# A change to a kernel

A Trainium2 kernel in Tile. Each change is traced through the code before it is run; then its result is given, and at the end why.

## The inputs

From the reference program:

~~~python
kernel_name = 'mk_adj_seq_d2_adj_512_4fa527'
~~~

The reference program's inputs, by name, type and shape:

~~~text
x: float32 [2708, 512]
adj: int32 [2708, 2708]
L0_gnn_Wq: float32 [512, 512]
L0_gnn_bq: float32 [512]
L0_gnn_Wk: float32 [512, 512]
L0_gnn_bk: float32 [512]
L0_gnn_Wv: float32 [512, 512]
L0_gnn_bv: float32 [512]
L0_gnn_Wo: float32 [512, 512]
L0_gnn_bo: float32 [512]
L0_gnn_W1: float32 [2048, 512]
L0_gnn_b1: float32 [2048]
L0_gnn_W2: float32 [512, 2048]
L0_gnn_b2: float32 [512]
L0_gnn_ln1_g: float32 [512]
L0_gnn_ln1_b: float32 [512]
L0_gnn_ln2_g: float32 [512]
L0_gnn_ln2_b: float32 [512]
L1_gnn_Wq: float32 [512, 512]
L1_gnn_bq: float32 [512]
L1_gnn_Wk: float32 [512, 512]
L1_gnn_bk: float32 [512]
L1_gnn_Wv: float32 [512, 512]
L1_gnn_bv: float32 [512]
L1_gnn_Wo: float32 [512, 512]
L1_gnn_bo: float32 [512]
L1_gnn_W1: float32 [2048, 512]
L1_gnn_b1: float32 [2048]
L1_gnn_W2: float32 [512, 2048]
L1_gnn_b2: float32 [512]
L1_gnn_ln1_g: float32 [512]
L1_gnn_ln1_b: float32 [512]
L1_gnn_ln2_g: float32 [512]
L1_gnn_ln2_b: float32 [512]
~~~

## The kernel

This version passes the check below. Parts that the changes do not touch are left out, as marked.

~~~python
from contextlib import ExitStack
import concourse.bass as bass
import concourse.tile as tile
from concourse import mybir
from concourse.masks import make_identity
from concourse._compat import with_exitstack
F32 = mybir.dt.float32
I32 = mybir.dt.int32
U16 = mybir.dt.uint16
BF16 = mybir.dt.bfloat16
AF = mybir.ActivationFunctionType
ALU = mybir.AluOpType
AX = mybir.AxisListType
PSUM = bass.MemoryType.PSUM
DRAM = bass.MemoryType.DRAM
P = 128
DM = 512
NH = 8
DK = DM // NH
FF = 2048
NC = DM // P
NP = NH // 2
NFC = FF // P
TB = 512
KB = 512
EPS = 1e-5
# ... lines 27 to 29 left out
LIST = 24
SEG = 247
# ... lines 32 to 35 left out
LAG = 3
# ... lines 37 to 39 left out
XB, XBS = 256, 11
# ... lines 41 to 58 left out
def by_rows(ctx: ExitStack, tc: tile.TileContext, x, xT, adj, layers, out):
    nc = tc.nc
    N = x.shape[0]
    NT = (N + P - 1) // P
    NKB = (N + KB - 1) // KB
    blocks = [(b, min(TB, N - b)) for b in range(0, N, TB)]
    const = ctx.enter_context(tc.tile_pool(name="const", bufs=1))
    big = ctx.enter_context(tc.tile_pool(name="big", bufs=1))
    dram = ctx.enter_context(tc.tile_pool(name="dram", bufs=1, space=DRAM))
    ident = const.tile([P, P], F32, name="ident")
    make_identity(nc, ident)
    mhalf = const.tile([P, 1], F32, name="mhalf")
# ... lines 71 to 77 left out
    def spread(pool, vec, name):
        t = pool.tile([P, DM], F32, name=name)
        nc.sync.dma_start(out=t, in_=vec.to_broadcast([P, DM]))
        return t
    def project(w, srcT):
        kT = big.tile([P, NP, N], F32, tag="kT", name="kT")
        v = big.tile([P, NT, DM], F32, tag="v", name="v")
        with tc.tile_pool(name="pw", bufs=1) as pw, tc.tile_pool(
            name="px", bufs=3
        ) as px, tc.tile_pool(name="pp", bufs=4, space=PSUM) as pp:
# ... lines 88 to 147 left out
    def attend(kT, v):
        with tc.tile_pool(name="aq", bufs=2) as aq, tc.tile_pool(
            name="am", bufs=2
        ) as am, tc.tile_pool(name="asc", bufs=4) as asc, tc.tile_pool(
            name="apt", bufs=6
        ) as apt, tc.tile_pool(name="asm", bufs=4) as asm, tc.tile_pool(
            name="ps_s", bufs=2, space=PSUM
        ) as ps_s, tc.tile_pool(name="ps_t", bufs=2, space=PSUM) as ps_t, tc.tile_pool(
# ... lines 156 to 202 left out
                nm = asm.tile([P, 2], F32, tag="nm", name="nm")
# ... lines 204 to 222 left out
                def flip(g):
                    pts = []
                    n = min(4, NT - g)
                    for a in range(2):
                        tp = ps_t.tile([P, 4, P], F32, tag="tp", name="tp")
                        for i in range(n):
                            nc.tensor.transpose(
                                tp[:, i, :r],
                                s[a][:r, (g + i) * P : (g + i + 1) * P],
                                ident[:r, :r],
                            )
                        pt = apt.tile([P, 4, P], F32, tag="pt", name="pt")
                        if a == 0:
                            nc.vector.tensor_copy(pt[:, :n, :r], tp[:, :n, :r])
                        else:
                            nc.scalar.copy(pt[:, :n, :r], tp[:, :n, :r])
                        pts.append(pt)
                    return g, n, pts
# ... lines 241 to 270 left out
            def finish(t, j, s, rb, ct):
                weigh(t, j, s, rb, ct)
                if j == NP - 1:
                    q0, r = t * P, min(P, N - t * P)
                    nc.sync.dma_start(out=chunked(cT_d)[:, :, q0 : q0 + r], in_=ct[:, :, :r])
# ... lines 276 to 287 left out
    def feed_forward(w, src, dst, dstT):
        w1 = big.tile([P, NC, FF], F32, tag="kT", name="w1")
        w2 = big.tile([P, NFC, DM], F32, tag="v", name="w2")
        with tc.tile_pool(name="fw", bufs=1) as fw, tc.tile_pool(
            name="fx", bufs=2
        ) as fx, tc.tile_pool(name="fh", bufs=NFC) as fh, tc.tile_pool(
            name="fs", bufs=4
        ) as fs, tc.tile_pool(name="ps_o", bufs=2, space=PSUM) as ps_o, tc.tile_pool(
            name="ps_t", bufs=2, space=PSUM
        ) as ps_t, tc.tile_pool(name="ps_f", bufs=3, space=PSUM) as ps_f:
# ... lines 298 to 326 left out
            e2 = spread(fw, w["ln2_b"], "e2")
            def norm(z, r, gain, shift):
                st = fs.tile([P, 6], F32, tag="st", name="st")
                nc.vector.bn_stats(st[:r], z[:r])
                mv = fs.tile([P, 2], F32, tag="mv", name="mv")
                nc.vector.bn_aggr(mv[:r], st[:r])
                va = fs.tile([P, 1], F32, tag="va", name="va")
                nc.vector.tensor_scalar(va[:r], mv[:r, 1:2], EPS, None, ALU.add)
                rd = fs.tile([P, 1], F32, tag="rd", name="rd")
                nc.gpsimd.tensor_tensor(rd[:r], va[:r], mhalf[:r], ALU.pow)
                nc.vector.tensor_scalar(
                    z[:r], z[:r], mv[:r, 0:1], rd[:r], ALU.subtract, ALU.mult
                )
                nc.vector.tensor_tensor(z[:r], z[:r], gain[:r], ALU.mult)
                nc.vector.tensor_tensor(z[:r], z[:r], shift[:r], ALU.add)
            def flip(z, r, to, t0):
                tp = ps_t.tile([P, NC, P], F32, tag="tp", name="tp")
                for c in range(NC):
                    nc.tensor.transpose(tp[:, c, :r], z[:r, c * P : (c + 1) * P], ident[:r, :r])
                nc.scalar.copy(to[:, :, t0 : t0 + r], tp[:, :, :r])
            def after_attention(i):
                b, bw = blocks[i]
                cg, xs = inputs.pop(i)
                hs = []
# ... lines 351 to 366 left out
            def turn(i, hs):
                b, bw = blocks[i]
                hT = fx.tile([P, NC, TB], F32, tag="hT", name="hT")
# ... lines 370 to 391 left out
            def finish(i, hs, fts):
                b, bw = blocks[i]
                oT = None
                if dstT is not None:
                    oT = fx.tile([P, NC, TB], F32, tag="cg", name="oT")
                for n, t0 in enumerate(range(0, bw, P)):
                    r = min(P, bw - t0)
                    ps = ps_o.tile([P, DM], F32, tag="po", name="po")
                    for f in range(NFC):
                        nc.tensor.matmul(
                            ps[:r],
                            fts[f][:, t0 : t0 + r],
                            w2[:, f, :],
                            start=(f == 0),
                            stop=(f == NFC - 1),
                        )
                    z = fs.tile([P, DM], F32, tag="z", name="z", bufs=3)
                    nc.vector.tensor_tensor(z[:r], ps[:r], hs[n][:r], ALU.add)
                    norm(z, r, g2, e2)
                    nc.sync.dma_start(out=dst[b + t0 : b + t0 + r, :], in_=z[:r])
                    if oT is not None:
                        flip(z, r, oT, t0)
                if oT is not None:
                    nc.sync.dma_start(out=chunked(dstT)[:, :, b : b + bw], in_=oT[:, :, :bw])
            hs = after_attention(0)
            hT = turn(0, hs)
            for i in range(len(blocks)):
                more = i + 1 < len(blocks)
# ... lines 420 to 423 left out
                if more:
                    hT = turn(i + 1, hs_next)
                finish(i, hs, fts)
                if more:
                    hs = hs_next
    for n, w in enumerate(layers):
        last = n == len(layers) - 1
# ... lines 431 to 434 left out
def by_edges(ctx: ExitStack, tc: tile.TileContext, x, xT, adj, layers, out, redo):
    nc = tc.nc
    N = x.shape[0]
    NT = (N + P - 1) // P
    LW = N - (NT - 1) * P
    NL = len(layers)
# ... lines 441 to 449 left out
    const = ctx.enter_context(tc.tile_pool(name="const", bufs=1))
    dram = ctx.enter_context(tc.tile_pool(name="dram", bufs=1, space=DRAM))
    wts = ctx.enter_context(tc.tile_pool(name="wts", bufs=1))
    rows = ctx.enter_context(tc.tile_pool(name="rows", bufs=1))
    small = ctx.enter_context(tc.tile_pool(name="small", bufs=4))
    dn = ctx.enter_context(tc.tile_pool(name="dn", bufs=2))
    ps_a = ctx.enter_context(tc.tile_pool(name="ps_a", bufs=1, space=PSUM))
    stage = ctx.enter_context(ExitStack())
    ps_f = ps = ps_s = None
    def places_of_psum(n, more=False):
# ... lines 460 to 462 left out
        ps = stage.enter_context(tc.tile_pool(name="ps", bufs=n, space=PSUM))
# ... lines 464 to 469 left out
    at = None
    ident = const.tile([P, P], F32, name="ident")
# ... lines 472 to 474 left out
    pr = ps.tile([P, DM], F32, tag="g", name="pr")
    for _ in range(WARM):
        nc.tensor.matmul(pr[:, :P], ones, ones, start=True, stop=True)
    mhalf = const.tile([P, 1], F32, name="mhalf")
# ... lines 479 to 483 left out
    ident_i = const.tile([P, NT], I32, name="ident_i")
# ... lines 485 to 490 left out
    xb_d = [None] + [dram.tile([N, DM], F32, name=f"xb_d{n}") for n in range(1, NL)]
# ... lines 492 to 495 left out
    def matrix(w, name, tag, by=None):
# ... lines 497 to 505 left out
    def row(w, name, tag=None):
# ... lines 507 to 509 left out
    def given_columns(w, by=nc.sync):
        cols = []
# ... lines 512 to 516 left out
    def lined(cols, by):
        pr = ps.tile([P, DM], F32, tag="g", name="pr")
        short = dn.tile([P, DM], F32, tag="row", name="short", bufs=3)
        for i, col in enumerate(cols):
# ... lines 521 to 529 left out
    def row_of(line, name, scale=None):
# ... lines 531 to 535 left out
    def project(xs, r, wm, name, other=False):
# ... lines 537 to 546 left out
    def rest(o, r):
        return [o[q * Q4 : q * Q4 + r] for q in range(1, 4)] if r <= Q4 else []
    def plus_rest(to, o, r, scale=None):
        for part in rest(o, r):
            if scale is None:
                nc.vector.tensor_tensor(to, part, to, ALU.add)
            else:
                nc.vector.scalar_tensor_tensor(to, part, scale, to, ALU.mult, ALU.add)
    def finish(steps):
        for _ in steps:
            pass
    def raw_columns(w, names, place):
        cols = []
        for i, name in enumerate(names):
# ... lines 561 to 567 stand in the diff
    def lists_of(pa):
        codes = [pa.tile([P, N], F32, tag=f"code{i}", name="code", bufs=1) for i in range(2)]
        def halves(code, kind, i):
# ... lines 571 to 580 left out
        nc.gpsimd.tensor_copy(diag, ident)
        parts = [(m, min(SEG, N - m)) for m in range(0, N, SEG)]
        eighth = pa.tile([P, NT, len(parts)], F32, tag="eighth", name="eighth", bufs=1)
# ... lines 584 to 607 left out
        by = pa.tile([P, LIST], F32, tag="by", name="by", bufs=1)
# ... lines 609 to 664 left out
        def counted():
# ... lines 666 to 683 left out
            b2, h2 = halved(before), halved(hot)
# ... lines 685 to 703 left out
            while step < LIST:
                nxt = pa.tile([P, LIST], F32, tag=f"run{k}", name=f"run{k}", bufs=1)
# ... lines 706 to 722 left out
        def ranked(hot, before, half):
            at = pa.tile([P, NT], F32, tag="at", name="at", bufs=1)
            for h in range(2):
                ts = slice(h * half, (h + 1) * half)
                pr = ps_a.tile([P, DM], F32, tag=f"a{h}", name="pr")
# ... lines 728 to 756 left out
            parts = []
            for h in range(2):
# ... lines 759 to 761 left out
                one = table[:, : half * P].rearrange("p (t c) -> p t c", c=P)
# ... lines 763 to 786 left out
        def inverted(parts):
            to = ps_a.tile([P, DM], F32, tag="a0", name="to")
# ... lines 789 to 807 left out
    def first(w, meanwhile):
        xg = []
        def load(by=nc.sync):
# ... lines 811 to 834 left out
        cols = given_columns(w, nc.scalar)
        wv = matrix(w, "Wv", "wv")
        pa = tc.tile_pool(name="pa", bufs=2)
        lists, counted, placing = lists_of(pa.__enter__())
        done, before = 0, None
# ... lines 840 to 878 left out
    def first_queries(bq, wq, parts, inverted, pa, tokens, last_keys, meanwhile):
# ... lines 880 to 896 left out
        for t in range(NT):
# ... lines 898 to 901 left out
            if t == 2:
# ... lines 903 to 905 left out
                at = ctx.enter_context(tc.tile_pool(name="at", bufs=2))
                for g in order[:3]:
                    own[g] = at.tile([P, DM], F32, tag="q", name="q", bufs=QB)
                to = dict(own)
# ... lines 910 to 940 left out
        xr = dn.tile([P, DM], F32, tag="row", name="xr", bufs=3)
        gather(xr[:r], x, ident_i[:r, g : g + 1])
        return xr
    def turned_own(g, xr):
        zT = dn.tile([P, NC, P], F32, tag="cT", name="zT", bufs=3)
# ... lines 946 to 952 left out
    def put(table, s, rows, group):
        move = nc.gpsimd.indirect_dma_start(
            out=table[:, :],
            out_offset=bass.IndirectOffsetOnAxis(ap=s, axis=0),
            in_=rows,
            in_offset=None,
            bounds_check=N - 1,
            oob_is_err=False,
        )
        tc.declare_no_dep(move.ins, group=group, reason="no two tokens have one place")
        tc.add_to_no_dep_group(group, move.ins)
        return move
# ... lines 965 to 982 left out
    def gather(to, table, s, most=N):
# ... lines 984 to 1005 left out
    class Tile:
        def __init__(self, g, q):
            self.g, self.r, self.q = g, size(g), q
            self.sc = at.tile([P, LIST, NH], F32, tag="sc", name="sc", bufs=2)
            self.p = at.tile([P, LIST, NH], F32, tag="p", name="p", bufs=2)
            self.acc = None
# ... lines 1012 to 1025 left out
        def weigh(self, kv, s0, c):
# ... lines 1027 to 1034 left out
            to = self.acc[:r] if s0 == 0 else kv[:r, :, DM:]
            for i in range(1, c):
                for h in range(NH):
                    hd = slice(h * DK, (h + 1) * DK)
                    nc.scalar.activation(
# ... lines 1040 to 1042 left out
                        scale=p[:r, s0 + i, h : h + 1],
# ... lines 1044 to 1054 left out
        def sums(self, peak):
# ... lines 1056 to 1069 left out
            su = small.tile([P, NH], F32, tag="su", name="su")
# ... lines 1071 to 1096 left out
    def loads(n):
        ready = []
        for g, s0, c in (chunk for g in order for chunk in chunks_of(g)):
            r = size(g)
            kv = rows_of_keys(n)
            for s in range(s0, s0 + c):
                load = gather(kv[:r, s - s0, :], kv_d[n], idx[:r, g, s : s + 1])
                for move in written[n]:
                    tc.add_manual_dep(
# ... lines 1106 to 1110 left out
                        reason="every row of keys is in its place",
                    )
                written[n].clear()
            ready.append(kv)
# ... lines 1115 to 1121 stand in the diff
        mv = small.tile([P, 2], F32, tag="mv", name="mv")
        nc.vector.bn_aggr(mv[:r], st[:r])
        va = small.tile([P, 1], F32, tag="va", name="va")
        nc.vector.tensor_scalar(va[:r], mv[:r, 1:2], EPS, None, ALU.add)
        rd = small.tile([P, 1], F32, tag="rd", name="rd")
        nc.gpsimd.tensor_tensor(rd[:r], va[:r], mhalf[:r], ALU.pow)
# ... lines 1128 to 1140 stand in the diff
            nc.tensor.transpose(tp[:, c, :r], z[:r, c * P : (c + 1) * P], ident[:r, :r])
        if shift is None:
            nc.scalar.copy(to, tp[:, :, :r])
            return
        for c in range(NC):
            nc.scalar.activation(
                to[:, c, :], tp[:, c, :r], AF.Identity, bias=shift[:, c : c + 1]
            )
    class Layer:
        def __init__(self, n, w):
            self.n, self.w, self.w1, self.w2, self.due = n, w, [], [], None
            self.apart, self.other = True, False
            self.stores = nc.sync
        def load_first(self):
            w = self.w
            self.wo = matrix(w, "Wo", "wo", nc.gpsimd if self.n == 0 else None)
            if self.n == 0:
                self.bo, place = row(w, "bo"), temp()
# ... lines 1159 to 1166 stand in the diff
            t = wts.tile([P, NC, 2 * P], F32, tag=f"w1_{j}", name="w1")
            by.dma_start(
                out=t, in_=chunked(self.w["W1"])[:, :, 2 * P * j : 2 * P * (j + 1)]
            )
            self.w1.append(t)
        def load_w2(self, j, by=nc.sync):
            t = wts.tile([P, 2, DM], F32, tag=f"w2_{j}", name="w2")
# ... lines 1174 to 1187 stand in the diff
            def sum_of(one, tag, other):
                t, u = row(w, one, tag), temp()
                nc.sync.dma_start(out=u, in_=other.to_broadcast([P, DM]))
                self.unsettled.append((t, u))
                return t
            if not part:
                self.e1b2 = sum_of("ln1_b", "e1b2", w["b2"])
                return
            self.g2 = row(w, "ln2_g")
            if self.n == NL - 1:
                self.e2 = row(w, "ln2_b", "e2")
            else:
                self.e2 = sum_of("ln2_b", "e2", layers[self.n + 1]["bo"])
        def load_next(self):
# ... lines 1202 to 1209 stand in the diff
                both = at.tile([P, SLOTS, DM], F32, tag="acc", name="zTs", bufs=2)
                places += [both[:, i] for i in range(SLOTS)]
            places += [at.tile([P, DM], F32, tag="cx", name="zTs", bufs=CXB) for _ in range(CXB)]
            places.append(temp())
            places = [place.rearrange("p (c t) -> p c t", c=NC) for place in places]
            for g, place in zip(tiles, places):
                nc.sync.dma_start(out=place, in_=zT_d[self.n][g])
            return list(zip(tiles, places))
        def two(self, tiles):
            both = dn.tile([P, 2, NC, P], F32, tag="hT", name="zTs", bufs=1)
# ... lines 1220 to 1222 left out
        def queries(self, tiles):
            zTs = []
            for i in range(len(tiles) + 1):
                while len(zTs) < min(i + 3, len(tiles)):
                    zT = dn.tile([P, NC, P], F32, tag="cT", name="zT", bufs=3)
# ... lines 1228 to 1234 left out
        def query(self, g, zT):
# ... lines 1236 to 1238 left out
            qs = dn.tile([P, DM], F32, tag="row", name="qs", bufs=3)
            nc.vector.scalar_tensor_tensor(
                qs[:r], q[:r], DK**-0.5, self.bq[:r], ALU.mult, ALU.add
            )
            plus_rest(qs[:r], q, r, DK**-0.5)
            self.kept()
            self.due = (g, qs)
        def kept(self):
            if self.due:
                g, qs = self.due
                r = size(g)
                self.stores.dma_start(out=q_d[self.n][g * P : g * P + r, :], in_=qs[:r])
            self.due = None
        def residuals(self, block):
            xbs = []
            for g in block:
                xb = dn.tile([P, DM], F32, tag="row", name="xb", bufs=3)
# ... lines 1256 to 1263 stand in the diff
                cT = dn.tile([P, NC, P], F32, tag="cT", name="cT", bufs=3)
                flip(cx, r, cT[:, :, :r], self.bv)
                cTs.append((g, r, cT))
            turn(block[0])
            xbs = xbs or self.residuals(block)
            yield
            if block == blocks[0]:
                turn(block[1])
                yield
            for i, xb in enumerate(xbs):
# ... lines 1274 to 1295 stand in the diff
            w = sum(size(g) for g in block)
            accs = [ps_a.tile([P, DM], F32, tag=f"a{i}", name=f"a{i}") for i in range(len(block))]
            fts = []
            apart = self.n == NL - 1 and block == blocks[-1]
            if apart:
                wide = [
                    at.tile([P, SLOTS, 2 * DM], F32, tag="kv", name="fts", bufs=KVB)
                    for _ in range(2)
                ]
                wide = [t.rearrange("p s (i w) -> p (s i) w", w=2 * P) for t in wide]
            def second(f, only=None, cols=slice(0, DM), to=None):
                c0 = 0
                for g, a in zip(block, accs):
                    a = a if to is None else to
                    r = size(g)
                    if only not in (None, g) or r <= Q4:
                        c0 += r
                        continue
                    nc.tensor.matmul(
                        a[:r, cols],
                        fts[f][:, c0 : c0 + r],
# ... lines 1317 to 1321 left out
            def quarters(f):
                c0 = 0
                for g, a in zip(block, accs):
# ... lines 1325 to 1334 left out
                    c0 += r
            for f in range(NFC):
                pf = ps_f.tile([P, DM], F32, tag="f", name="pf")
                for c in range(NC):
                    nc.tensor.matmul(
                        pf[:, :w],
                        self.w1[f // 2][:, c, f % 2 * P : f % 2 * P + P],
                        hT[:, c, :w],
# ... lines 1343 to 1345 left out
                if apart:
                    ft = wide[f // 8][:, f % 8, :]
                else:
                    ft = dn.tile([P, 2 * P], F32, tag="ft", name="ft", bufs=4)
                nc.scalar.activation(ft[:, :w], pf[:, :w], AF.Relu, bias=self.b1[:, f : f + 1])
                fts.append(ft)
                if f >= LAG and not apart:
                    second(f - LAG)
                if not apart and f % 4 == 3 and f < NFC - 1:
                    quarters(f)
                if apart and f % 4 == 0 and f:
                    quarters(f - 1)
                yield None
            if apart:
                for f in range(4):
                    second(f, block[1], slice(0, DM // 2))
                quarters(NFC - 1)
            for g in () if apart else block:
                for f in range(NFC - LAG, NFC):
                    second(f, g)
# ... lines 1366 to 1371 stand in the diff
                if apart and r > Q4:
                    st = small.tile([P, 2, 6], F32, tag="st2", name="st2", bufs=1)
                    for i in range(2):
                        cols = slice(i * DM // 2, (i + 1) * DM // 2)
                        if i:
                            a = ps_f.tile([P, DM], F32, tag="f", name="pf")
                        for f in range(0 if i else 4, NFC):
# ... lines 1379 to 1389 stand in the diff
        def prepared(self):
            place = wts.tile([P, NC, DM], F32, tag="wq", name="forms")
            place = place.rearrange("p c n -> p (c n)")
            W = 2 * P
            self.slots = [place[:, i * W : (i + 1) * W] for i in range(3)]
            sums = place[:, 3 * W : 6 * W].rearrange("p (two s t) -> p two s t", two=2, t=P)
            self.sums = [sums[:, i] for i in range(2)]
            self.other_slots = [place[:, i * W : (i + 1) * W] for i in range(3, 6)]
            self.more_fts = [place[:, i * W : (i + 1) * W] for i in (6, 7)]
# ... lines 1399 to 1417 left out
                j, i = n // 3 % (NFC // 2 - 1), (2, 0, 1)[n % 3]
                nc.sync.dma_start(out=self.slots[i], in_=form_d[j, i])
                self.asked += 1
        def feed_forward_by_seven(self, k, block, hs, hT):
            J, W = NFC // 2 - 1, 2 * P
            L, R = slice(0, W), slice(W, DM)
            a0, a1 = (ps_a.tile([P, DM], F32, tag=f"a{i}", name=f"a{i}") for i in range(2))
            c0, c1 = (ps_s.tile([P, DM], F32, tag=f"c{i}", name=f"c{i}") for i in range(2))
            fts = []
            base = 3 * J * (k - FORMED - 1)
            def sums(j):
                f0, f1 = fts[2 * j], fts[2 * j + 1]
                s = self.sums[j % 2]
                nc.vector.tensor_tensor(s[:, 0], f1[:, P:], f0[:, P:], ALU.add)
                nc.vector.tensor_tensor(f0[:, P:], f0[:, :P], f0[:, P:], ALU.subtract)
                nc.vector.tensor_tensor(s[:, 1], s[:, 0], f0[:, :P], ALU.subtract)
                nc.vector.tensor_tensor(s[:, 2], f1[:, :P], s[:, 1], ALU.subtract)
            def products(j):
                f0, f1, w, s = fts[2 * j], fts[2 * j + 1], self.w2[j], self.sums[j % 2]
                t2, t3, t4 = self.slots
                first, last = j == 0, j == J - 1
                for to, left, right, start, stop in (
                    (a1[:, L], f1[:, P:], t4, first, last),
                    (c0[:, R], s[:, 1], t2, first, False),
                    (c1[:, L], f0[:, P:], t3, first, False),
                    (c0[:, L], f0[:, :P], w[:, 0, L], False, last),
                    (a0[:, L], f1[:, :P], w[:, 1, L], first, False),
                    (c1[:, R], s[:, 0], w[:, 0, R], False, last),
                    (a0[:, R], s[:, 2], w[:, 1, R], False, last),
                ):
                    nc.tensor.matmul(to, left, right, start=start, stop=stop)
# ... lines 1449 to 1477 left out
            for cols in (L, R):
                for i in range(2):
                    f, w = 2 * J + i, self.w2[J]
                    nc.tensor.matmul(
                        a1[:, cols],
                        fts[f][:, P:],
                        w[:, i, cols],
# ... lines 1485 to 1488 left out
            zA, zB = hs
            u2 = dn.tile([P, W], F32, tag="ft", name="u2", bufs=4)
            u34 = dn.tile([P, DM], F32, tag="row", name="u34", bufs=3)
# ... lines 1492 to 1495 left out
            nc.scalar.copy(u2, c0[:, L])
            nc.vector.tensor_tensor(zA[:, L], u2, zA[:, L], ALU.add)
# ... lines 1498 to 1511 stand in the diff
            zTs = []
            def turn(i):
                g, z = block[i], zs[i]
                r = size(g)
# ... lines 1516 to 1522 stand in the diff
                turn(1)
            yield
            for i, (g, z) in enumerate(zip(block, zs)):
                r, zT = size(g), zTs[i]
                kv = kvs[:, i, :]
                k = project(lambda c: zT[:, c, :r], r, self.kv[0], "k")
                nc.vector.tensor_tensor(kv[:r, :DM], k[:r], self.bk[:r], ALU.add)
                plus_rest(kv[:r, :DM], k, r)
                if len(zTs) == 1:
                    turn(1)
                v = project(lambda c: zT[:, c, :r], r, self.kv[1], "v")
# ... lines 1534 to 1546 stand in the diff
    blocks += [(4, 13), (3, 14), (2, 15), (1, 16), (NT - 1, 0)]
    NB = len(blocks)
    order = [g for block in blocks for g in block]
    def attend(n, got):
        peak = small.tile([P, NT], F32, tag="peak", name="peak", bufs=1)
# ... lines 1552 to 1560 left out
        kv = next(loaded)
# ... lines 1562 to 1564 left out
        for k, step in enumerate(steps):
            if step:
                g, s0, c, i, last = step
# ... lines 1568 to 1595 left out
    def settled():
        held = small.tile([P, 1], F32, tag="held", name="held", bufs=1)
        nc.vector.tensor_reduce(held, flags, AX.X, ALU.min)
        yield
        pr = ps.tile([P, DM], F32, tag="g", name="pr")
# ... lines 1601 to 1618 left out
    got = {}
    ahead = attend(0, got)
    early = {}
# ... lines 1622 to 1626 left out
    def beside_queries(t):
# ... lines 1628 to 1635 left out
        if t > OWN + 1:
            advance(0.65)
        if t == NT - 10:
# ... lines 1639 to 1645 stand in the diff
            next(early[0])
            for _ in blocks[0]:
                next(early[0])
        if t == NT - 2:
            *_, early[0] = early[0]
            early[0] = early[0], now.turned(blocks[0], early[0])
    def temp():
        return dn.tile([P, DM], F32, tag="h", name="temp", bufs=4)
    first_queries(*first(layers[0], beside_keys), beside_queries)
    behind, pool = None, []
    for n in range(NL):
        last = n == NL - 1
        nxt = None if last else Layer(n + 1, layers[n + 1])
        if n > 0:
            streamed = now.queries(order[10:16])
            got = {}
            ahead = attend(n, got)
            for _ in range(2):
                now.query(*pool.pop(0))
            next(ahead)
            both = now.two(order[8:10])
            pool += [(g, both[:, i]) for i, g in enumerate(order[8:10])]
            next(streamed)
# ... lines 1669 to 1673 left out
            for i, _ in enumerate(streamed):
                if i == 1:
                    both = now.two(order[16:18])
                if i == 4:
                    now.stores = nc.sync
# ... lines 1679 to 1685 stand in the diff
            next(early[n])
            for _ in blocks[0]:
                next(early[n])
            streamed = now.queries(order[18 : 2 * AHEAD])
            next(streamed)
            now.query(order[17], both[:, 1])
            advance(0.6)
            next(streamed)
            advance(0.6)
            *_, hs = early[n]
            early[n] = hs, now.turned(blocks[0], hs)
            asking = now.queries(blocks[AHEAD])
            next(asking)
            finish(streamed)
# ... lines 1700 to 1706 stand in the diff
                asking = iter(())
            if n > 0 and 0 < k < NB - AHEAD:
                asking = now.queries(blocks[k + AHEAD])
# ... lines 1710 to 1714 left out
            if seven:
                working = now.feed_forward_by_seven(k, block, hs, hT)
            else:
                working = now.feed_forward(block, hs, hT)
# ... lines 1719 to 1737 stand in the diff
                    hT = now.turned(blocks[k + 1], hs_next)
                advance((PACE7 if seven else (PACE if k else PACES)[n])[f])
                if f in (0, 3, 7, 9) and (f or k):
                    next(asking, None)
# ... lines 1742 to 1748 left out
                if last and not more and f == 8:
                    checked()
                if last and not more and f == 10:
# ... lines 1752 to 1756 left out
                if not last:
# ... lines 1758 to 1761 left out
                    if (k, f) == (0, 13):
                        now.kv.append(matrix(nxt.w, "Wv", "wv", nc.scalar))
                    if (k, f) == (1, 0):
                        now.settle()
                        short = lined(now.cols, nc.sync)
                    if (k, f) == (NB - 1, 0):
                        places.clear()
                        now.wq = matrix(nxt.w, "Wq", "wq")
                    if (k, f) == (1, 2):
                        now.bk = row_of(short[0], "bk")
                        nxt.bq = row_of(short[1], "bq", DK**-0.5)
                if not last and not more:
                    if f % 2:
                        nxt.load_w1(f // 2)
                        if f > 2:
                            nxt.load_w2(f // 2 - 1)
                    if f == 6:
                        nxt.load_first()
                        nxt.load_second(0, temp)
                    if f == 13:
                        nxt.settle()
# ... lines 1783 to 1789 stand in the diff
        if not last:
            nxt.wq = now.wq
            for _ in range(2):
                nxt.query(*pool.pop(0))
                if len(pool) % 2:
                    next(behind)
            nxt.kept()
            for g in order[:2]:
                own[g] = asked(n + 1, g)
            finish(behind)
            behind = None
            now = nxt
    return again
def gnn_transformer(tc: tile.TileContext, x, xT, adj, layers, out):
    nc = tc.nc
    with tc.tile_pool(name="result", bufs=1) as result:
# ... lines 1806 to 1823 left out
        return nc.dram_tensor(name, a.shape, _mybir.dt.from_np(a.dtype), kind="ExternalInput").ap()
# ... lines 1825 to 1842 left out
~~~

## The check

Each version is built for the chip and then run in the instruction-level simulator with its race detector on. The run must end, and the outputs must be finite and agree with the reference within bounds. A version can fail by a data race, a semaphore race, a deadlock, NaN or inf, wrong values, a read of memory that it has not written, or a refusal by the build. The simulator fills memory that was never written with NaN and refuses most reads of bytes that still belong to an earlier tile. Tile gives a tile its slot at its first write; tiles of one tag take their slots in the order in which the code first writes them, while other ready work may be reordered; a deadlock over slots is found when the kernel is built.

## Change 1, to the kernel above

~~~diff
--- before.py
+++ after.py
@@ -561,7 +561,7 @@
             raw = place[:NC, i * P : (i + 1) * P]
             nc.sync.dma_start(out=raw, in_=w[name].rearrange("o (c p) -> (o c) p", p=P))
             t = small.tile([P, NC], F32, tag=name, name=name, bufs=1)
-            cols.append((t, raw, 1.0 if name == "bv" else -1.0))
+            cols.append((t, raw))
         return cols
     def size(g):
         return min(P, N - g * P)
@@ -1115,7 +1115,7 @@
             if len(ready) > EARLY:
                 yield ready.pop(0)
         yield from ready
-    def norm(z, r, gain, shift, st=None, between=None):
+    def norm(z, r, gain, shift=None, st=None):
         if st is None:
             st = small.tile([P, 6], F32, tag="st", name="st")
             nc.vector.bn_stats(st[:r], z[:r])
@@ -1128,13 +1128,49 @@
         nc.vector.scalar_tensor_tensor(
             z[:r], z[:r], mv[:r, 0:1], gain[:r], ALU.subtract, ALU.mult
         )
-        if between:
-            between()
+        if shift is None:
+            nc.vector.tensor_scalar(z[:r], z[:r], rd[:r], None, ALU.mult)
+            return
         nc.vector.scalar_tensor_tensor(z[:r], z[:r], rd[:r], shift[:r], ALU.mult, ALU.add)
-    def spread(z):
-        st = small.tile([P, 6], F32, tag="st", name="st")
-        nc.vector.bn_stats(st, z)
-        return st
+    class Norm:
+        def __init__(self, z, r, gain, junk):
+            self.z, self.r, self.gain, self.junk = z, r, gain, junk
+        def total(self, one, other):
+            r = self.r
+            su = small.tile([P, 1], F32, tag="zsum", name="zsum", bufs=2)
+            nc.vector.tensor_tensor_reduce(
+                out=self.z[:r],
+                in0=one,
+                in1=other,
+                scale=1.0,
+                scalar=0.0,
+                op0=ALU.add,
+                op1=ALU.add,
+                accum_out=su[:r],
+            )
+            self.nm = small.tile([P, 1], F32, tag="nm", name="nm", bufs=2)
+            nc.vector.tensor_scalar(self.nm[:r], su[:r], -1.0 / DM, None, ALU.mult)
+            return self
+        def squares(self):
+            r = self.r
+            self.sq = small.tile([P, 1], F32, tag="sq", name="sq", bufs=2)
+            nc.scalar.activation(
+                self.junk[:r], self.z[:r], AF.Square, bias=self.nm[:r], accum_out=self.sq[:r]
+            )
+        def centred(self):
+            r, z, nm = self.r, self.z, self.nm
+            va = small.tile([P, 1], F32, tag="va", name="va")
+            nc.gpsimd.tensor_scalar(va[:r], self.sq[:r], 1.0 / DM, EPS, ALU.mult, ALU.add)
+            self.rd = small.tile([P, 1], F32, tag="rd", name="rd")
+            nc.gpsimd.tensor_tensor(self.rd[:r], va[:r], mhalf[:r], ALU.pow)
+            nc.vector.scalar_tensor_tensor(
+                z[:r], z[:r], nm[:r], self.gain[:r], ALU.add, ALU.mult
+            )
+        def scaled(self):
+            r, z = self.r, self.z
+            nc.scalar.activation(z[:r], z[:r], AF.Copy, scale=self.rd[:r])
+    def added_row(z, r, row):
+        nc.gpsimd.dma_start(out=z[:r], in_=row[:r], accum_op=ALU.add)
     def flip(z, r, to, shift=None):
         tp = ps.tile([P, NC, P], F32, tag="g", name="tp")
         for c in range(NC):
@@ -1159,8 +1195,8 @@
             else:
                 place = dn.tile([P, DM], F32, tag="row", name="raw", bufs=3)
             self.g1 = row(w, "ln1_g")
-            self.unsettled = raw_columns(w, ("bv", "b2"), place)
-            self.bv, self.nb2 = [col[0] for col in self.unsettled]
+            self.unsettled = raw_columns(w, ("bv", "ln1_b"), place)
+            self.bv, self.e1 = [col[0] for col in self.unsettled]
             self.b1 = small.tile([P, NFC], F32, tag="b1", name="b1", bufs=2)
             nc.sync.dma_start(out=self.b1, in_=w["b1"])
         def load_w1(self, j, by=nc.sync):
@@ -1174,14 +1210,13 @@
             by.dma_start(out=t, in_=chunked(self.w["W2"])[:, 2 * j : 2 * j + 2, :])
             self.w2.append(t)
         def settle(self):
-            for t in self.unsettled:
-                if len(t) == 2:
-                    nc.vector.tensor_tensor(t[0], t[0], t[1], ALU.add)
+            for to, t in self.unsettled:
+                if t.shape[0] == P:
+                    nc.vector.tensor_tensor(to, to, t, ALU.add)
                     continue
-                to, raw, sign = t
                 pr = ps.tile([P, DM], F32, tag="g", name="pr")
-                nc.tensor.transpose(pr[:, :NC], raw, ident[:NC, :NC])
-                nc.vector.tensor_scalar(to, pr[:, :NC], sign, None, ALU.mult)
+                nc.tensor.transpose(pr[:, :NC], t, ident[:NC, :NC])
+                nc.vector.tensor_copy(to, pr[:, :NC])
             self.unsettled = []
         def load_second(self, part, temp):
             w = self.w
@@ -1202,8 +1237,8 @@
             nxt = layers[self.n + 1]
             self.cols = given_columns(nxt)
             place = dn.tile([P, DM], F32, tag="row", name="raw", bufs=3)
-            self.unsettled += raw_columns(nxt, ("bo",), place)
-            self.nbo = self.unsettled[-1][0]
+            self.unsettled += raw_columns(self.w, ("ln2_b",), place)
+            self.e2c = self.unsettled[-1][0]
         def preloaded(self, tiles, temp):
             places = []
             for _ in range(2):
@@ -1256,8 +1291,8 @@
                 fetch(self.n, xb, x if self.n == 0 else xb_d[self.n], g)
                 xbs.append(xb)
             return xbs
-        def attended(self, block, got, xbs=None):
-            cTs, hs = [], []
+        def attended(self, block, got, xbs=None, soon=False):
+            cTs, hs, norms = [], [], []
             def turn(g):
                 r = size(g)
                 cx = got.pop(g)
@@ -1274,22 +1309,35 @@
                 g, r, cT = cTs[i]
                 o = project(lambda c: cT[:, c, :r], r, self.wo, "o")
                 h = dn.tile([P, DM], F32, tag="h", name="h", bufs=4)
-                nc.vector.tensor_tensor(h[:r], o[:r], xb[:r], ALU.add)
-                plus_rest(h[:r], o, r)
-                if self.n == 0:
-                    nc.vector.tensor_tensor(h[:r], h[:r], self.bo[:r], ALU.add)
-                norm(h, r, self.g1, self.e1b2)
+                parts = [o[:r]] + rest(o, r)
+                last = xb[:r]
+                for part in parts if soon else parts[:-1]:
+                    nc.vector.tensor_tensor(h[:r], part, last, ALU.add)
+                    last = h[:r]
+                if soon:
+                    if self.n == 0 and block == blocks[0]:
+                        nc.vector.tensor_tensor(h[:r], h[:r], self.bo[:r], ALU.add)
+                    norm(h, r, self.g1)
+                else:
+                    norms.append(Norm(h, r, self.g1, xb).total(parts[-1], last))
                 hs.append(h)
                 if len(cTs) == 1:
                     turn(block[1])
+                for one in norms[-1:]:
+                    one.squares()
                 yield
+            for one in norms:
+                one.centred()
+            yield
+            for one in norms:
+                one.scaled()
             yield hs
         def turned(self, block, hs):
             hT = dn.tile([P, NC, 2 * P], F32, tag="hT", name="hT", bufs=1)
             c0 = 0
             for g, h in zip(block, hs):
                 r = size(g)
-                flip(h, r, hT[:, :, c0 : c0 + r], self.nb2)
+                flip(h, r, hT[:, :, c0 : c0 + r], self.e1)
                 c0 += r
             return hT
         def feed_forward(self, block, hs, hT):
@@ -1366,6 +1414,7 @@
                     if g == block[-1] and f == NFC - LAG:
                         quarters(NFC - 1)
             zs = []
+            soon = block == blocks[-1]
             for g, a, h in zip(block, accs, hs):
                 r = size(g)
                 z, st = h, None
@@ -1379,11 +1428,14 @@
                             second(f, g, cols, a)
                         nc.vector.tensor_tensor(z[:r, cols], a[:r, cols], h[:r, cols], ALU.add)
                         nc.vector.bn_stats(st[:r, i], z[:r, cols])
-                else:
+                elif soon:
                     nc.vector.tensor_tensor(z[:r], a[:r], h[:r], ALU.add)
                     plus_rest(z[:r], a, r)
-                norm(z, r, self.g2, self.e2, st)
-                if self.n == NL - 1:
+                else:
+                    zs.append(Norm(z, r, self.g2, a).total(a[:r], h[:r]))
+                    continue
+                norm(z, r, self.g2, self.e2 if apart else None, st)
+                if apart:
                     put(out, ident_i[:r, g : g + 1], z[:r], "out")
                 zs.append(z)
             yield zs
@@ -1498,14 +1550,27 @@
             nc.vector.tensor_tensor(u2, c0[:, R], u2, ALU.add)
             nc.vector.tensor_tensor(pair(u34), pair(c1), twice(u2), ALU.add)
             nc.vector.tensor_tensor(zB[:, R], c1[:, R], zB[:, R], ALU.add)
-            nc.vector.tensor_tensor(zA, a0, zA, ALU.add)
-            nc.vector.tensor_tensor(zB, a1, zB, ALU.add)
             nc.vector.tensor_tensor(zA[:, R], u34[:, R], zA[:, R], ALU.add)
             nc.vector.tensor_tensor(pair(zB), pair(zB), twice(u34[:, L]), ALU.add)
-            stB = []
-            norm(zA, P, self.g2, self.e2, between=lambda: stB.append(spread(zB)))
-            norm(zB, P, self.g2, self.e2, stB[0])
-            yield list(hs)
+            yield [Norm(z, P, self.g2, a).total(a, z) for z, a in ((zA, a0), (zB, a1))]
+        def ended(self, block, norms):
+            for one in norms:
+                one.squares()
+                yield
+            for one in norms:
+                one.centred()
+            yield
+            for one in norms:
+                one.scaled()
+            yield
+            if self.n < NL - 1:
+                return
+            for one in norms:
+                added_row(one.z, one.r, self.e2)
+            yield
+            for g, one in zip(block, norms):
+                put(out, ident_i[: one.r, g : g + 1], one.z[: one.r], "out")
+            yield
         def keys_values(self, block, zs):
             n = self.n + 1
             kvs = at.tile([P, SLOTS, 2 * DM], F32, tag="kv", name="kvs", bufs=KVB)
@@ -1516,7 +1581,7 @@
                 zT = dn.tile([P, NC, P], F32, tag="cT", name="zT", bufs=3)
                 if r < P:
                     nc.gpsimd.memset(zT, 0.0)
-                flip(z, r, zT[:, :, :r], self.nbo)
+                flip(z, r, zT[:, :, :r], self.e2c)
                 zTs.append(zT)
             turn(0)
             if block != blocks[-1]:
@@ -1534,13 +1599,16 @@
                 nc.scalar.copy(kv[:r, DM:], v[:r])
                 plus_rest(kv[:r, DM:], v, r)
                 nc.sync.dma_start(out=zT_d[n][g], in_=zT)
-                nc.sync.dma_start(out=xb_d[n][g * P : g * P + r, :], in_=z[:r])
+                added_row(z, r, self.e2)
                 yield
             for i, g in enumerate(block):
                 r = size(g)
                 written[n].append(
                     put(kv_d[n], ident_i[:r, g : g + 1], kvs[:r, i, :], f"kv{n}")
                 )
+            for g, z in zip(block, zs):
+                r = size(g)
+                nc.sync.dma_start(out=xb_d[n][g * P : g * P + r, :], in_=z[:r])
             yield
     now = Layer(0, layers[0])
     blocks = [(20, 19), (18, 17), (8, 9), (7, 10), (6, 11), (5, 12)]
@@ -1639,7 +1707,7 @@
             early[0] = now.residuals(blocks[0])
         if t == NT - 8:
             until(blocks[0][0])
-            early[0] = now.attended(blocks[0], got, early[0])
+            early[0] = now.attended(blocks[0], got, early[0], True)
             next(early[0])
         if t == NT - 7:
             until(blocks[0][1])
@@ -1679,7 +1747,7 @@
                 if len(got) < 2 or i < 3:
                     advance(0.65)
             until(blocks[0][0])
-            early[n] = now.attended(blocks[0], got)
+            early[n] = now.attended(blocks[0], got, None, True)
             next(early[n])
             now.query(order[16], both[:, 0])
             until(blocks[0][1])
@@ -1700,7 +1768,7 @@
             now.apart = False
             now.load_w2(NFC // 2 - 1)
         hs, hT = early[n]
-        projecting = xbs = None
+        projecting = xbs = tail = None
         for k, block in enumerate(blocks):
             more = k + 1 < NB
             if k or n == 0:
@@ -1719,19 +1787,30 @@
             for f, zs in enumerate(working):
                 if f == NFC:
                     break
+                if f == 2:
+                    for g, h in zip(block, hs):
+                        added_row(h, size(g), now.e1b2)
+                if tail and f in (0, 1, 2, 3, 5, 8):
+                    next(tail, None)
                 if f in (5, 6, 7, 8) and behind:
                     next(behind)
                 if more and n == 0 and f == 5 + 2 * (k == 0):
                     xbs = now.residuals(blocks[k + 1])
-                if more and f == 10 + 2 * (k + n == 0):
+                if more and n == 0 and f == 8 + 2 * (k == 0):
+                    for g, xb in zip(blocks[k + 1], xbs):
+                        added_row(xb, size(g), now.bo)
+                soon = k + n == 0
+                if more and f == 10 + 2 * soon:
                     until(blocks[k + 1][0])
-                    projecting = now.attended(blocks[k + 1], got, xbs)
+                    projecting = now.attended(blocks[k + 1], got, xbs, soon)
                     xbs = None
                     next(projecting)
-                if more and f == 11 + 2 * (k + n == 0):
+                if more and f == 11 + 2 * soon:
                     until(blocks[k + 1][1])
                     next(projecting)
-                if more and f == 12 + 2 * (k + n == 0):
+                if more and (f == 12 or f == 13) and not soon:
+                    next(projecting)
+                if more and f == 14:
                     *_, hs_next = projecting
                 if more and f == NFC - 1:
                     finish(asking)
@@ -1783,7 +1862,9 @@
                     if f == 7:
                         finish(ahead)
                         pool += nxt.preloaded(order[:8], temp)
+            tail = now.ended(block, zs) if more else None
             if not last:
+                zs = [one.z for one in zs] if more else zs
                 behind = now.keys_values(block, zs)
             if more:
                 hs = hs_next
~~~

### Trace

1. Hunks in order.
   - `raw_columns` returns pairs without a sign.
   - `norm` gets an optional `shift` and loses `between`. `spread(z)` goes.
   - Class `Norm` arrives (small tags `zsum`, `nm`, `sq`, two slots each; `va`, `rd` with the pool's four), and so does `added_row`, an accumulating DMA on the gpsimd queue.
   - `load_first` makes columns of bv and ln1_b. `settle` tells its cases apart by shape. `load_next` makes a column of ln2_b.
   - `attended` splits its normalisation over more yields. `turned` adds `self.e1`.
   - `feed_forward` and `feed_forward_by_seven` return `Norm` objects whose junk is the `a0`/`a1` PSUM tile.
   - `ended` is new. `keys_values` adds row e2 late and stores to `xb_d` at its end.
   - The main loop adds `tail`, the rows e1b2 at f == 2 and bo at f == 8 or 10, and new steps of `projecting`.

2. Does the algebra hold? Formerly h carried ln1_b + b2 and the turn subtracted b2. Now h is normalised without a shift, `flip(h, r, ..., self.e1)` adds ln1_b to the turned copy, and `added_row(h, size(g), now.e1b2)` adds both to h at f == 2. The turned copy is emitted before that block's loop, so it holds norm + ln1_b, and the residual holds norm + ln1_b + b2. Likewise `flip(z, ..., self.e2c)` gives norm + ln2_b, then e2 = ln2_b + next bo is added and stored to `xb_d`. Both sums agree with the old ones.

3. Is bo of layer 0 added once? The early block passes `soon` True and takes `if self.n == 0 and block == blocks[0]`. For k = 0 the rows `xbs` are fetched at f = 7, bo is added at f = 10, and `attended` begins at f = 12. For k = 5 the steps are 5, 8, 10. Block 1 is `soon` but not `blocks[0]`, so bo is not added twice. Later layers hold it in `xb_d`.

4. Does `settle` choose correctly? `raw = place[:NC, ...]` has NC = 4 partitions, and the rows of `sum_of` have P = 128. The test `t.shape[0] == P` separates them. For a raw column the transpose takes [4, 128] to [128, 4], and `tensor_copy(to, pr[:, :NC])` fills the column. The sign is now +1 for all, as step 2 needs. `e2c` is filled at (1, 0) by `now.settle()`, and its first use is `next(behind)` at k = 1, f = 5.

5. Yields of `attended`, k = 3, not soon: f = 10 turns the first tile; f = 11 projects i = 0 and runs its squares; f = 12 does i = 1; f = 13 runs `centred`; f = 14 drains `scaled` and `hs`. With `soon` at k = 0: f = 12 and 13, then `*_, hs_next` at 14 takes the rest, whose last item is `hs`. The early block has one more yield for `turn(block[1])`, matched by `next(early[0])` and the loop of two, and the later star assignment drains it. The turn at f = NFC - 1 = 15 follows in every case.

6. Yields of `ended`: nexts at f = 0, 1, 2, 3, 5, 8 meet squares, squares, centred, scaled, row e2, put. In a layer that is not last the generator returns after scaled, and `next(tail, None)` absorbs it. `keys_values` first flips z at f = 5, after `scaled` at f = 3. Its four steps are turn, i = 0, i = 1, puts and stores, at f = 5, 6, 7, 8. No z is flipped unnormalised.

7. Can the junk write in PSUM hit the next block's accumulator? `a0` and `a1` have one slot each. `squares` is emitted at f = 0 and f = 1. The next `feed_forward` first writes the new tiles at f = 3 at the earliest, by `second(f - LAG)`, so the old tiles' last accesses precede in code. For `feed_forward_by_seven` the place of the first `products(0)` is left out; it needs fts[0] and fts[1]. Even if it were emitted before the second square, that square depends only on z and `nm`, so it is ready and can be placed first, and the matmul waits for the release. The Trainium skill's PSUM page states that ScalarE writes with a 4-byte dtype are legal and do not alter the written-bits; the next group's `start` decides those anyway.

8. Slots of tag `h`, four: a middle block holds two previous z and two current h. The z end at f = 8 (store or put) and new h begin at f = 11 and 12. The last block of a layer needs more care: `nxt.load_second(0, temp)` at f = 6 wants a fifth tile, and `preloaded` at f = 7 a sixth, whereas the stores of z that free the slots moved from f = 6 and 7 to f = 8. Could this lock? The store needs `added_row`, which needs the flip and e2; none needs the temp's data, and the temp's consumer is `settle` at f = 13 or a later query. The waiting load is not ready, while the store is, so the store can be placed ahead on the sync queue. No later `h` tile stands in front of it. This delays but makes no cycle.

9. Other slots. `nm` has two: the tail's pair ends with `centred` at f = 2, and the next pair begins at f = 11. `sq` and `zsum` follow it. `row` has three: xb now lives until `squares`, which is emitted in the same step as its add, so two are held and one is left for `qs`. Column tag `ln1_b` has one slot: the successor is written at f = 13 of the last block, after the final turn at k = NB - 2. Row `e1b2` is reloaded at f = 6, after its last read at f = 2. Whether small's unseen lines also use tag `nm` is not shown.

10. Operands. `total` reads one PSUM and one SBUF tensor, or for the short tile a PSUM quarter plus h; the PSUM page limits VectorE to one PSUM input, which holds. The short tile sums `parts[:-1]` first and the last in `total`, so four quarters and xb are all counted. In `feed_forward` the short tile sits in `blocks[-1]`, which takes `soon` or the `apart` halves, with `plus_rest` kept. `va` and `rd` on gpsimd use SBUF only. `scaled` gives Copy a per-partition scale and no bias tensor.

11. The accumulating DMA: the DMA page ties accumulate to the GpSimd queue and warns that nothing holds the bytes between its read and write. `added_row` issues from `nc.gpsimd`, and its target is a tracked tile: the writer before it (`scaled`, `norm` or the fetch) and the reader after it (the store, `put` or the residual add) are ordered through z, h or xb. The `out` group only lifts order between puts, as the reason text "no two tokens have one place" says. One DMA names each element once.

12. Seven-product sum: a0 and a1 are now added last by `total(a, z)` instead of before u34; all additions remain, zB still gets u34's left half in both halves, so only rounding moves. The negated mean is `-su/DM`, the variance is squares over DM plus EPS, and the power is mhalf, which equals the old statistics.

13. Last block: `more` is false, so `tail` is None and zs are plain tiles; `zs = [one.z ...]` is skipped. In the last layer `apart` gives e2 and puts directly; otherwise the norm is unshifted for `keys_values`. Space grows by six [P, 1] tiles, which is small, and the total cannot be formed.

14. Weighing: no fault was found on the printed lines. The riskiest new access is the later release of z against the temp at f = 6, closed by the store depending on nothing that the temp feeds; next is the junk in `a0`/`a1`, closed by `squares` at f = 0 and 1 ahead of `second(f - LAG)`. Remaining doubt lies in the left-out seven loop and the space. The forecast is a pass.

Verdict before the run: it passes the check (chance of passing: 79 in 100).

### Result

The version deadlocked.

~~~text
DeadlockException: Deadlock detected!
Tile temp_8256 (needed by I-8257, InstDMACopy from kernel.py::1225) is waiting for a slot of tag 'h' of pool 'dn' (bufs=4); all of that tag's slots are held by h_7370, h_7413, h_7941, h_7988.
If the tiles on a line above must be live at the same time, raise bufs= for their tag or give some of them another tag.
  line 1920, in kernel: with _tile.TileContext(nc) as tc:
~~~

## Trying a fix

The message names temp_8256, whose first write at line 1225 is the broadcast load in `sum_of`; counted from the hunks, that is `nxt.load_second(0, temp)` at f == 6 of a layer's last block. By the code's order, h_7370 and h_7413 are likely the previous block's z, h_7941 and h_7988 the current h: four of four slots. Formerly each z was stored in its own step, f == 6 and 7, ahead of the temp that needs its slot. The change moved both `xb_d` stores to f == 8, behind the sync load that waits for them. Step 8 let a store overtake that load; the deadlock speaks against it. A store must precede each temp, including `preloaded`'s at f == 7. Storing directly after `added_row` supplies both without more space.

~~~diff
--- before.py
+++ after.py
@@ -1601,4 +1601,5 @@
                 nc.sync.dma_start(out=zT_d[n][g], in_=zT)
                 added_row(z, r, self.e2)
+                nc.sync.dma_start(out=xb_d[n][g * P : g * P + r, :], in_=z[:r])
                 yield
             for i, g in enumerate(block):
@@ -1607,7 +1608,4 @@
                     put(kv_d[n], ident_i[:r, g : g + 1], kvs[:r, i, :], f"kv{n}")
                 )
-            for g, z in zip(block, zs):
-                r = size(g)
-                nc.sync.dma_start(out=xb_d[n][g * P : g * P + r, :], in_=z[:r])
             yield
     now = Layer(0, layers[0])
~~~

At f == 6 `next(behind)` now emits the first z's store before `load_second` asks for a slot, and at f == 7 the second store precedes `preloaded`. Each store needs only its accumulated row, which needs the flip and e2, all earlier in code. No tile or byte is added. The sync queue now meets the wait on the accumulate sooner, without a cycle. A hidden second fault in the left-out lines or in the numerics remains the main risk. Chance of passing: 77 in 100.

The patched version passed the check.

The run confirms that the place of the `xb_d` stores decided the outcome; it did not test the queue's ordering apart from the slots, and the patched version was not run on a chip. The patch cures the fault for the check and gives up the change's delay of these stores until after the `put` calls. Requesting both temps at f == 8, after `next(behind)`, might be another place to mend; that was not run. Line 1225 serves both branches of `load_second`, and the call for its second branch is not printed, so the message alone does not show that the waiting load is the one at f == 6; that is inferred from the printed order.

## Why change 1 failed

A tile beyond the slots of its tag waits for the last use of an earlier holder, so that use has to come ahead of the request in any order that the build keeps. That a later DMA on `nc.sync` is held behind a waiting load is inferred from the code order; the passing run fits it without testing it, and the message names the holders, not that link.

On a chip. The build stops while the instructions are being ordered, so no program exists and nothing reaches a chip.

The trace in hindsight. Step 8 went wrong. It found the right tag, count and moved stores, then closed with "the store can be placed ahead on the sync queue" and "This delays but makes no cycle." It saw that the slot's release comes after its request, but took the lack of a data dependence on the temp as enough for the store to pass the waiting load. Its sentence "No later `h` tile stands in front of it" is false as well: the load into the temp of `preloaded` at f == 7 comes before both stores in the code. The allowance that other ready work may be reordered does not promise that this store is moved; the patched version passes with the stores emitted first.

Step 14 repeated the same closure, calling the release safe because the store depends "on nothing that the temp feeds". The yield counts of steps 5 and 6 hold.

To carry over. When a change moves a tile's last use later, recount the tag at each later request in code order: with every slot held, a release emitted after the request, above all on the same DMA queue, should be counted as a risk of deadlock, and not trusted to be reordered because its data are ready.
